# A change to a kernel

A Trainium2 kernel in raw Bass. Each change is traced through the code before it is run; then its result is given, and at the end why.

## The inputs

From the reference program:

~~~python
kernel_name = 'mk_early_fusion_d1_tok_img1024_r4_cbb99f'
~~~

The reference program's inputs, by name, type and shape:

~~~text
x: float32 [8, 3, 128, 128]
txt: float32 [8, 128, 256]
L0_tok_ln1_g: float32 [768]
L0_tok_ln1_b: float32 [768]
L0_tok_W: float32 [768, 256]
L0_tok_b: float32 [256]
L0_tok_ln2_g: float32 [256]
L0_tok_ln2_b: float32 [256]
L0_attn_norm_g: float32 [256]
L0_attn_norm_b: float32 [256]
L0_attn_Wq: float32 [256, 1024]
L0_attn_Wkv: float32 [256, 2048]
L0_attn_q_scale: float32 [64]
L0_attn_k_scale: float32 [64]
L0_attn_null_kv: float32 [16, 4, 64]
L0_attn_Wout: float32 [1024, 256]
L0_ffn_W_up: float32 [1024, 256]
L0_ffn_W_down: float32 [256, 1024]
L0_ffn_W_q: float32 [512, 256]
L0_ffn_keys: float32 [4, 64, 2, 64]
L0_ffn_down_embed: float32 [1024, 256]
L0_ffn_up_embed: float32 [1024, 256]
~~~

## The kernel

This version passes the check below. Parts that the changes do not touch are left out, as marked.

~~~python
from contextlib import ExitStack
import concourse.bass as bass
from concourse import mybir
B, TXT, DIM = 8, 128, 256
GRID, PATCH, CH = 8, 16, 3
NPATCH = GRID * GRID
PDIM = CH * PATCH * PATCH
N = NPATCH + TXT
P = 128
TILES = B * N // P
GROUPS = 4
TPG = TILES // GROUPS
TOK = TPG * P
HEADS, DH, NULL = 16, 64, 2
PAIRS = HEADS // 2
INNER = HEADS * DH
QB = N // 2
KA = QB + NULL
KEYS = N + NULL
SC = KA + KEYS
VAT = 3 * QB
DC = DIM // P
PC = PDIM // P
FF = 1024
FC = FF // P
RH, RN, NKEY, TOPK = 4, 64, 64, 8
EXPERTS = 1024
EX = EXPERTS // NKEY
EC = EXPERTS // P
SEL_LEN = 37
EPS = 1e-5
BIG = 3.0e38
def build_program(nc, patches, txt, ln1_g, ln1_b, tokW, tok_b, ln2_g, ln2_b, norm_g, norm_b, Wq, Wkv,
                  q_scale, k_scale, null_k, null_v, Wout, WupT, WdownT, WrT, keysT, downT, upE, out):
    fp32, fp16, u32 = mybir.dt.float32, mybir.dt.float16, mybir.dt.uint32
    ALU = mybir.AluOpType
    ACT = mybir.ActivationFunctionType
    AX = mybir.AxisListType
    ctx = ExitStack()
    with ctx:
        phase = ExitStack()
        def sb(name, shape, dt=fp32):
            return ctx.enter_context(nc.sbuf_tensor(name, shape, dt))
        def tmp(name, shape, dt=fp32):
            return phase.enter_context(nc.sbuf_tensor(name, shape, dt))
        def sem(name):
            return ctx.enter_context(nc.semaphore(name))
        ln1g_sb = sb("ln1g_sb", [P, PC])
        ln1b_sb = sb("ln1b_sb", [P, PC])
        rows_sb = sb("rows_sb", [P, 3, DIM])
# ... lines 51 to 59 left out
        ident = sb("ident", [P, P])
        qk_raw = sb("qk_raw", [P, 2])
        qks = sb("qks", [P, 1])
        half = sb("half", [P, 16])
# ... lines 64 to 72 left out
        hid = sb("hid", [P, TILES, DIM])
# ... lines 74 to 76 left out
        def early(*shape):
            n = 1
            for k in shape:
                n *= k
            taken[0] += n
            v = scratch[:, taken[0] - n:taken[0]]
            return v if len(shape) == 1 else v.rearrange("p (a b) -> p a b", b=shape[1])
        pat = early(GROUPS, PDIM)
        tokW_sb = early(PC, DIM)
        pn = early(PDIM)
        pT = early(PC, P)
        tk = early(DIM)
        tk2 = early(DIM)
        tk3 = early(DIM)
        anorm = early(TPG, DIM)
        xhat = early(TPG, DIM)
        Wq_sb = tmp("Wq_sb", [P, DC, INNER])
        Wkv_sb = tmp("Wkv_sb", [P, DC, 2 * INNER])
        dist = tmp("dist", [QB, SC])
        slope = tmp("slope", [QB, HEADS])
        st = tmp("st", [P, 6, 6])
        mv = tmp("mv", [P, 6, 2])
        rstd = tmp("rstd", [P, 6])
        aT_all = tmp("aT_all", [P, DC, TILES * P])
        xnT_all = tmp("xnT_all", [P, DC, TILES * P])
        aT = tmp("aT", [P, DC, TOK])
# ... lines 103 to 110 left out
        V = tmp("V", [KA, 2, 4, P])
        pbias = tmp("pbias", [QB, 2, SC])
        S = tmp("S", [QB, 2, SC])
# ... lines 114 to 118 left out
        O = tmp("O", [QB, 2, 4, P])
# ... lines 120 to 158 left out
        phase.close()
        psum = ctx.enter_context(nc.psum_tensor("psum", [P, 8 * 512], fp32))
        bank = [psum[:, i * 512:(i + 1) * 512] for i in range(8)]
        ld_pat, ld_tok, ld_attn, ld_misc, ld_ffn, ld_txt, st_out = map(sem, (
            "ld_pat", "ld_tok", "ld_attn", "ld_misc", "ld_ffn", "ld_txt", "st_out"))
        c_ident, c_pool, c_spread, c_bias, c_qks, c_null, c_nullT, c_nullk = map(sem, (
            "c_ident", "c_pool", "c_spread", "c_bias", "c_qks", "c_null", "c_nullT", "c_nullk"))
        t_stats, t_rstd, t_norm, t_tr, t_pT, t_mm, t_bias, t_out = map(sem, (
            "t_stats", "t_rstd", "t_norm", "t_tr", "t_pT", "t_mm", "t_bias", "t_out"))
        g_stats, g_rstd, g_norm, g_tr, g_T, g_slot, g_slotv = map(sem, (
            "g_stats", "g_rstd", "g_norm", "g_tr", "g_T", "g_slot", "g_slotv"))
        a_qk, a_raw, a_v, a_sq, a_ss, a_rn, a_qkn, a_trq, a_trk, a_bias, a_qT, a_kT, a_nk, a_V, a_nv = map(sem, (
            "a_qk", "a_raw", "a_v", "a_sq", "a_ss", "a_rn", "a_qkn", "a_trq", "a_trk", "a_bias", "a_qT", "a_kT", "a_nk",
            "a_V", "a_nv"))
# ... lines 173 to 183 left out
        def wait_alone(engine, semaphore, value, name):
            engine.wait_ge(semaphore, value)
            engine.sem_inc(passed[name])
        def steps(engine, step):
            step(-1, 1, True, True, False, False)
            step(0, 0, True, True, True, False)
            with engine.Fori(0, TILES // 2 - 2) as tt:
                for k in range(1, 3):
                    step(tt * 2 + k, k % 2, True, True, True, True)
            step(TILES - 3, 1, True, True, True, True)
            step(TILES - 2, 0, False, True, True, True)
            step(TILES - 1, 1, False, False, True, True)
            step(TILES, 0, False, False, False, True)
        block = ctx.enter_context(nc.Block())
        @block.sync
        def _(sp):
            sp.dma_start(pat[:], patches.rearrange("(g p) d -> p g d", p=P)).then_inc(ld_pat, 16)
            sp.dma_start(tokW_sb[:], tokW.rearrange("(c p) n -> p c n", p=P)).then_inc(ld_tok, 16)
            sp.dma_start(ln1g_sb[:], ln1_g).then_inc(ld_tok, 16)
            sp.dma_start(ln1b_sb[:], ln1_b).then_inc(ld_tok, 16)
            for k, row in enumerate((tok_b, ln2_g, ln2_b)):
                sp.dma_start(rows_sb[:, k, :], row).then_inc(ld_tok, 16)
            for g in range(GROUPS):
                sp.dma_start(hid[NPATCH:P, TPG * g, :], txt[2 * g, 0:NPATCH, :]).then_inc(ld_txt, 16)
                sp.dma_start(hid[0:NPATCH, TPG * g + 1, :], txt[2 * g, NPATCH:TXT, :]).then_inc(ld_txt, 16)
                sp.dma_start(hid[:, TPG * g + 2, :], txt[2 * g + 1, :, :]).then_inc(ld_txt, 16)
            for dst, src in ((qk_raw[:, 0:1], q_scale), (qk_raw[:, 1:2], k_scale),
                             (nullk[:].rearrange("r a d -> r (a d)"), null_k),
                             (nullv[QB:QB + NULL, :], null_v), (ng_sb[:], norm_g), (nb_sb[:], norm_b)):
                sp.dma_start(dst, src).then_inc(ld_misc, 16)
            for dst, src in ((Wq_sb, Wq), (Wkv_sb, Wkv), (Wout_sb, Wout)):
                sp.dma_start(dst[:], src.rearrange("(c p) n -> p c n", p=P)).then_inc(ld_attn, 16)
            for dst, src in ((Wr_sb, WrT), (Wup_sb, WupT), (down_sb, downT), (Wdn_sb, WdownT),
                             (up_sb, upE)):
                sp.dma_start(dst[:], src.rearrange("(c p) n -> p c n", p=P)).then_inc(ld_ffn, 16)
            sp.wait_ge(c_pool, 1)
            sp.dma_start(keyB[0:RN, :, 0:NKEY], keysT[0:RN]).then_inc(ld_ffn, 16)
            sp.dma_start(keyB[RN:P, :, NKEY:P], keysT[RN:P]).then_inc(ld_ffn, 16)
            def store(t):
                sp.wait_ge(f_res, t + 1)
                sp.dma_start(out[bass.ds(t, 1)].rearrange("a p d -> p (a d)"),
                             hid[:, bass.ds(t, 1), :].rearrange("p a d -> p (a d)")).then_inc(st_out, 16)
            def attended(t):
                sp.dma_start(oTs[:], oT[:, :, bass.ds(t * P, P)]).then_inc(f_in, 16)
            sp.wait_ge(a_oT, GROUPS * PAIRS + 1)
            attended(0)
            sp.wait_ge(f_yo, 1)
            attended(1)
            with sp.Fori(0, TILES - 2) as t:
                sp.wait_ge(f_yo, t + 2)
                attended(t + 2)
            with sp.Fori(0, TILES) as t:
                store(t)
            sp.wait_ge(st_out, 16 * TILES)
        @block.gpsimd
        def _(pool):
# ... lines 240 to 271 left out
                           allow_small_or_imprecise_dtypes=True).then_inc(c_pool, 1)
            nc.gpsimd.iota(ioy[:], pattern=[[32, NKEY], [1, TOPK]], base=1, channel_multiplier=0,
                           allow_small_or_imprecise_dtypes=True).then_inc(c_pool, 1)
            wait_alone(pool, c_null, 2, "pool")
            nc.gpsimd.tensor_scalar(nullk_ss[:], nullk_ss[:], 1e-24, None, ALU.max).then_inc(c_null, 1)
            pool.wait_ge(c_null, 3)
            nc.gpsimd.tensor_tensor(nullk_ss[:], nullk_ss[:], half[0:2 * PAIRS, 0:2], ALU.pow).then_inc(c_null, 1)
            def inv_norms(n):
                wait_alone(pool, a_ss, n + 1, "pool")
                nc.gpsimd.tensor_scalar(rn[:], ss[:], 1e-24, None, ALU.max).then_inc(a_rn, 1)
                pool.wait_ge(a_rn, 2 * n + 1)
                nc.gpsimd.tensor_tensor(rn[:], rn[:], half[:, 0:4 * TPG], ALU.pow).then_inc(a_rn, 1)
                wait_alone(pool, a_rn, 2 * n + 2, "pool")
            def null_keys(n, m, s):
                for b in range(2):
                    nc.gpsimd.tensor_copy(kT[:, s, b, QB:KA], nullkT[:, bass.ds(m, 1), :].rearrange("p a n -> p (a n)")).then_inc(a_nk, 1)
                wait_alone(pool, a_nk, 2 * n + 2, "pool")
            def null_values(n, m, s):
                for b in range(2):
                    nc.gpsimd.tensor_copy(V[QB:KA, s, 2 * b, :], nullv[QB:KA, bass.ds(m * P, P)]).then_inc(a_nv, 1)
                wait_alone(pool, a_nv, 2 * n + 2, "pool")
            def pair_bias(n, m, hh):
                nc.gpsimd.tensor_tensor(pbias[:, hh, :], dist[:], slope[:, bass.ds(m * 2 + hh, 1)].broadcast_to([QB, SC]),
                                        ALU.mult).then_inc(a_bias, 1)
            with pool.Fori(0, GROUPS) as g:
                for k in range(2):
                    wait_alone(pool, t_stats, g * 7 + (3, 5)[k], "pool")
                    nc.gpsimd.tensor_scalar(rstd[:, k:k + 1], mv[:, k, 1:2], EPS, None, ALU.add).then_inc(t_rstd, 1)
                    pool.wait_ge(t_rstd, g * 4 + 2 * k + 1)
                    nc.gpsimd.tensor_tensor(rstd[:, k:k + 1], rstd[:, k:k + 1], half[:, 0:1], ALU.pow).then_inc(t_rstd, 1)
                for k in range(2):
                    wait_alone(pool, g_stats, g * 12 + 6 * (k + 1), "pool")
                    rs = rstd[:, TPG * k:TPG * (k + 1)]
                    nc.gpsimd.tensor_scalar(rs, mv[:, TPG * k:TPG * (k + 1), 1], EPS, None, ALU.add).then_inc(g_rstd, 1)
                    pool.wait_ge(g_rstd, g * 4 + 2 * k + 1)
                    nc.gpsimd.tensor_tensor(rs, rs, half[:, 0:TPG], ALU.pow).then_inc(g_rstd, 1)
            pool.wait_ge(c_bias, HEADS)
            pool.wait_ge(c_nullT, 2)
            pool.wait_ge(ld_misc, 96)
            inv_norms(0)
            inv_norms(1)
# ... lines 313 to 326 left out
            def group(n0, last):
                with pool.Fori(0, PAIRS // 2 - 1) as j:
                    for s in range(2):
                        pair(n0 + j * 2 + s, s, j * 2 + (s + 1), True)
                pair(n0 + (PAIRS - 2), 0, PAIRS - 1, not last)
                if not last:
                    pair(n0 + (PAIRS - 1), 1, 0, True)
# ... lines 334 to 336 left out
            def ffn_norm(t):
                wait_alone(pool, f_stats, 2 * t + 2, "pool")
                nc.gpsimd.tensor_scalar(frs[:], fmv[:, 1:2], EPS, None, ALU.add).then_inc(f_rstd, 1)
                pool.wait_ge(f_rstd, 2 * t + 1)
                nc.gpsimd.tensor_tensor(frs[:], frs[:], half[:, 0:1], ALU.pow).then_inc(f_rstd, 1)
            def probabilities(t, h):
                if not isinstance(t, int) or t > 0:
                    pool.wait_ge(f_sil, 4 * t + h - 3)
                nc.gpsimd.tensor_tensor(
                    pxy[:, h], exn[:, h, :].unsqueeze(2).broadcast_to([P, EX, NKEY]),
                    epx[:, RH * EX + h * NKEY:RH * EX + (h + 1) * NKEY].unsqueeze(1).broadcast_to([P, EX, NKEY]),
                    ALU.mult).then_inc(f_px, 1)
            def add_head(t, h):
                pool.wait_ge(f_wh, 4 * t + h + 1)
                if h >= 2:
                    pool.wait_ge(f_sum, 3 * t + h - 1)
                elif not isinstance(t, int) or t > 0:
                    pool.wait_ge(f_trw, t)
                a = wh[:, 0, :] if h == 1 else wsum[:]
                nc.gpsimd.tensor_tensor(wsum[:], a, wh[:, h % 2, :], ALU.add).then_inc(f_sum, 1)
            def step(t, slot, a, b, c, d):
                if c:
# ... lines 359 to 369 left out
            steps(pool, step)
        @block.vector
        def _(dve):
            dve.wait_ge(ld_misc, 96)
            nc.vector.tensor_tensor(qks[:], qk_raw[:, 0:1], qk_raw[:, 1:2], ALU.mult).then_inc(c_qks, 1)
            nc.vector.tensor_tensor(nullk_sq[:], nullk[:], nullk[:], ALU.mult).then_inc(c_null, 1)
            dve.wait_ge(c_qks, 1)
            nc.vector.tensor_scalar(qks[:], qks[:], -8.0, None, ALU.mult).then_inc(c_qks, 1)
            dve.wait_ge(c_null, 1)
            nc.vector.tensor_reduce(nullk_ss[:], nullk_sq[:], axis=AX.X, op=ALU.add).then_inc(c_null, 1)
            dve.wait_ge(ld_pat, 16)
            dve.wait_ge(ld_tok, 96)
            dve.wait_ge(ld_txt, 16 * 3 * GROUPS)
            with dve.Fori(0, GROUPS) as g:
                x = pat[:, bass.ds(g, 1), :].rearrange("p a d -> p (a d)")
                for k in range(2):
                    nc.vector.bn_stats(st[:, k, :], x[:, k * (PDIM // 2):(k + 1) * (PDIM // 2)]).then_inc(t_stats, 1)
                wait_alone(dve, t_stats, g * 7 + 2, "dve")
                nc.vector.bn_aggr(mv[:, 0, :], st[:, 0:2, :]).then_inc(t_stats, 1)
                dve.wait_ge(t_rstd, g * 4 + 2)
                nc.vector.tensor_scalar(pn[:], x, mv[:, 0, 0:1], rstd[:, 0:1], ALU.subtract, ALU.mult).then_inc(t_norm, 1)
                dve.wait_ge(t_mm, g + 1)
                nc.vector.tensor_tensor(tk[:], bank[2][:, 0:DIM], rows_sb[:, 0, :], ALU.add).then_inc(t_bias, 1)
                dve.wait_ge(t_bias, g + 1)
                nc.vector.bn_stats(st[:, 2, :], tk[:]).then_inc(t_stats, 1)
                wait_alone(dve, t_stats, g * 7 + 4, "dve")
                nc.vector.bn_aggr(mv[:, 1, :], st[:, 2, :]).then_inc(t_stats, 1)
                dve.wait_ge(t_rstd, g * 4 + 4)
                nc.vector.tensor_scalar(tk2[:], tk[:], mv[:, 1, 0:1], rstd[:, 1:2], ALU.subtract, ALU.mult).then_inc(t_stats, 1)
                dve.wait_ge(t_stats, g * 7 + 6)
                nc.vector.tensor_tensor(tk3[:], tk2[:], rows_sb[:, 1, :], ALU.mult).then_inc(t_stats, 1)
                dve.wait_ge(t_stats, g * 7 + 7)
                for lo, tile in ((0, 0), (NPATCH, 1)):
                    dst = hid[lo:lo + NPATCH, bass.ds(g * TPG + tile, 1), :].rearrange("p a d -> p (a d)")
                    nc.vector.tensor_tensor(dst, tk3[lo:lo + NPATCH, :], rows_sb[lo:lo + NPATCH, 2, :],
                                            ALU.add).then_inc(t_out, 1)
                wait_alone(dve, t_out, g * 2 + 2, "dve")
                hg = hid[:, bass.ds(g * TPG, TPG), :]
                for k, (src, dst) in enumerate(((hg, anorm), (anorm, xhat))):
                    if k == 1:
                        dve.wait_ge(g_norm, g * 6 + 3)
                    for t in range(TPG):
                        nc.vector.bn_stats(st[:, TPG * k + t, :], src[:, t, :]).then_inc(g_stats, 1)
                    for t in range(TPG):
                        wait_alone(dve, g_stats, g * 12 + 6 * k + 1 + t, "dve")
                        nc.vector.bn_aggr(mv[:, TPG * k + t, :], st[:, TPG * k + t, :]).then_inc(g_stats, 1)
                    dve.wait_ge(g_rstd, g * 4 + 2 * k + 2)
                    for t in range(TPG):
                        nc.vector.tensor_scalar(dst[:, t, :], src[:, t, :], mv[:, TPG * k + t, 0:1],
                                                rstd[:, TPG * k + t:TPG * k + t + 1], ALU.subtract,
                                                ALU.mult).then_inc(g_norm, 1)
            dve.wait_ge(c_null, 4)
            nc.vector.tensor_tensor(nullk[:], nullk[:], nullk_ss[:].unsqueeze(2).broadcast_to([2 * PAIRS, 2, DH]),
                                    ALU.mult).then_inc(c_nullk, 1)
            def qk_norms(n):
                dve.wait_ge(a_sq, n + 1)
                nc.vector.tensor_reduce(ss[:], sq.rearrange("p (a d) -> p a d", d=DH), axis=AX.X,
                                        op=ALU.add).then_inc(a_ss, 1)
            def qk_scale(n, s):
                dve.wait_ge(a_rn, 2 * n + 2)
                x = qk[:, s, :].rearrange("p (a d) -> p a d", d=DH)
                nc.vector.tensor_tensor(x, x, rn[:].unsqueeze(2).broadcast_to([P, 4 * TPG, DH]),
                                        ALU.mult).then_inc(a_qkn, 1)
            def row_min(n, u):
                b, hh = divmod(u, 2)
# ... lines 435 to 444 left out
            def of_head(x, s, u):
                b, hh = divmod(u, 2)
                return x[:, s, 4 * b:4 * b + 4].rearrange("p (q h) -> p q h", h=2)[:, :, hh:hh + 1]
            def probs_copy(n, u, s):
                dve.wait_ge(a_trp, 4 * n + u + 1)
                nc.vector.reciprocal(of_head(rrec, s, u), of_head(rowsum, s, u)).then_inc(a_rec, 1)
                nc.vector.tensor_copy(pTs[:, u % 2, 0:2 * QB], bank[5 + u % 2][0:KA, 0:2 * QB]).then_inc(a_pT, 1)
                nc.vector.tensor_copy(pTs[0:QB, u % 2, 2 * QB:3 * QB],
                                      bank[5 + u % 2][0:QB, 2 * QB:3 * QB]).then_inc(a_pT, 1)
            def out_scale(n, u, s):
                b, hh = divmod(u, 2)
                dve.wait_ge(a_rec, 4 * n + u + 1)
                dve.wait_ge(a_pv, 4 * n + u + 1)
                nc.vector.tensor_tensor(O[:, s, 2 * b:2 * b + 2, hh * DH:(hh + 1) * DH],
                                        bank[5 + u % 2][0:QB, VAT:VAT + 2 * DH].rearrange("p (q d) -> p q d", d=DH),
                                        of_head(rrec, s, u).broadcast_to([QB, 2, DH]), ALU.mult).then_inc(a_on, 1)
            def operands(g):
                for dst, src in ((aT, aT_all), (xnT, xnT_all)):
                    nc.vector.tensor_copy(dst[:], src[:, :, bass.ds(g * TOK, TOK)]).then_inc(g_slot, 1)
            def operand_v(g):
                nc.vector.tensor_copy(aTv[:], aT_all[:, :, bass.ds(g * TOK, TOK)]).then_inc(g_slotv, 1)
# ... lines 466 to 522 left out
            def ffn_norm(t):
                dve.wait_ge(f_rstd, 2 * t + 2)
                nc.vector.tensor_scalar(fn[:], hid[:, bass.ds(t, 1), :].rearrange("p a d -> p (a d)"), fmv[:, 0:1],
                                        frs[:], ALU.subtract, ALU.mult).then_inc(f_norm, 1)
            def gates(t, slot, h):
                dve.wait_ge(f_px, 4 * t + h + 1)
                if h == 0:
                    dve.wait_ge(f_dot, 2 * t + 2)
                x = pxy[:, h].rearrange("p x y -> p (x y)")
                nc.vector.tensor_tensor(x, dot[:, slot, :], x, ALU.mult).then_inc(f_gate, 1)
# ... lines 533 to 543 left out
                def sel(ins):
                    ins.then_inc(f_sel, 1)
                    done[0] += 1
                    return done[0]
                def after(k):
                    wait_alone(dve, f_sel, (t + 1) * SEL_LEN + k, "dve")
# ... lines 550 to 644 left out
            def last_expert(t):
                wait_alone(dve, f_wsil, t + 1, "dve")
                if not isinstance(t, int) or t > 0:
                    wait_alone(dve, f_last, 2 * t, "dve")
                nc.vector.tensor_tensor_reduce(out=cand2[:].rearrange("p h a b -> p (h a b)"), in0=wsil[:], in1=chov[:].rearrange("p h a b -> p (h a b)"),
                                               scale=1.0, scalar=0.0, op0=ALU.mult, op1=ALU.add,
                                               accum_out=wlast[:]).then_inc(f_last, 1)
            def add_last(t):
                dve.wait_ge(f_sum, 3 * t + 3)
                nc.vector.tensor_tensor(wsum[:, EXPERTS - 1:EXPERTS], wsum[:, EXPERTS - 1:EXPERTS], wlast[:],
                                        ALU.add).then_inc(f_last, 1)
            def finish(t):
                dve.wait_ge(f_y, t + 1)
                x = hid[:, bass.ds(t, 1), :].rearrange("p a d -> p (a d)")
                nc.vector.tensor_tensor(x, x, bank[7][:, 0:DIM], ALU.add).then_inc(f_res, 1)
            ffn_hid(0)
            ffn_norm(0)
            steps(dve, step)
        @block.scalar
        def _(ac):
            ac.wait_ge(ld_tok, 96)
            ac.wait_ge(ld_misc, 96)
            def raw(n, k, s):
                cnt = (4 * P, 2 * P)[k]
                ac.wait_ge(a_qk, 2 * n + k + 1)
                nc.scalar.copy(qk[:, s, 4 * P * k:4 * P * k + cnt], bank[k][:, 0:cnt]).then_inc(a_raw, 1)
            def squares(n, s):
                ac.wait_ge(a_raw, 2 * n + 2)
                nc.scalar.activation(sq, qk[:, s, :], ACT.Square).then_inc(a_sq, 1)
# ... lines 674 to 681 left out
            def qk_copies(n, s):
                ac.wait_ge(a_trq, n + 1)
                nc.scalar.activation(qT[:, s, :], bank[0][:, 0:TOK], ACT.Copy, scale=qks[:]).then_inc(a_qT, 1)
                ac.wait_ge(a_trk, n + 1)
                src = bank[1][:, 0:TOK].rearrange("p (b n) -> p b n", b=2)
                nc.scalar.copy(kT[:, s, :, 0:QB], src[:, :, 0:QB]).then_inc(a_kT, 1)
                nc.scalar.copy(kT[:, s, :, KA:KEYS], src[:, :, QB:N]).then_inc(a_kT, 1)
            def v_copy(n, s):
                ac.wait_ge(a_v, n + 1)
                nc.scalar.copy(V[0:QB, s].rearrange("p c d -> p (c d)"), bank[2][0:QB, :]).then_inc(a_V, 1)
            def pair(n, g, m, s, c1, c2, c3):
# ... lines 693 to 709 left out
                dst = oT[:, bass.ds(m, 1), bass.ds(g * TOK, TOK)].rearrange("p a n -> p (a n)")
                nc.scalar.copy(dst, bank[7][:, 0:TOK]).then_inc(a_oT, 1)
            ac.sem_inc(a_oT)
            ac.wait_ge(c_qks, 2)
            with ac.Fori(0, GROUPS) as g:
                ac.wait_ge(t_tr, g + 1)
                for c in range(PC):
                    nc.scalar.activation(pT[:, c, :], bank[c // 4][:, (c % 4) * P:(c % 4 + 1) * P], ACT.Identity,
                                         bias=ln1b_sb[:, c:c + 1], scale=ln1g_sb[:, c:c + 1]).then_inc(t_pT, 1)
                for c in range(DC):
                    ac.wait_ge(g_tr, g * 4 + c + 1)
                    nc.scalar.copy(aT_all[:, c, bass.ds(g * TOK, TOK)], bank[3 + c][:, 0:TOK]).then_inc(g_T, 1)
                for c in range(DC):
                    ac.wait_ge(g_tr, g * 4 + 2 + c + 1)
                    nc.scalar.activation(xnT_all[:, c, bass.ds(g * TOK, TOK)], bank[5 + c][:, 0:TOK], ACT.Identity,
                                         bias=nb_sb[:, c:c + 1], scale=ng_sb[:, c:c + 1]).then_inc(g_T, 1)
            ac.wait_ge(c_nullT, 1)
            nc.scalar.copy(nullkT[:].rearrange("p m n -> p (m n)"), bank[7][:, 0:2 * PAIRS]).then_inc(c_nullT, 1)
            for k in range(2):
                raw(0, k, 0)
# ... lines 730 to 755 left out
            def fT_copy(t, slot):
                ac.wait_ge(f_trf, t + 1)
                nc.scalar.copy(fT[:, slot].rearrange("p c n -> p (c n)"), bank[6][:, DIM:2 * DIM]).then_inc(f_fT, 1)
            def rq_copy(t):
                ac.wait_ge(f_rq, t + 1)
                nc.scalar.copy(rqT[:].rearrange("p c n -> p (c n)"), bank[4][:]).then_inc(f_rqT, 1)
            def sim_copy(t, slot):
                ac.wait_ge(f_simp, t + 1)
                nc.scalar.copy(sim[:, slot].rearrange("p a h k -> p (a h k)"), bank[5][:]).then_inc(f_sim, 1)
            def dot_copy(t, slot, k):
                ac.wait_ge(f_dotp, 2 * t + k + 1)
                nc.scalar.copy(dot[:, slot, k * 512:(k + 1) * 512], bank[6 + k][:]).then_inc(f_dot, 1)
            def dense_silu(t, slot):
                for k in range(2):
                    ac.wait_ge(f_up, 2 * t + k + 1)
                    nc.scalar.activation(act[:, slot, 4 * k:4 * k + 4, :].rearrange("p c n -> p (c n)"), bank[4 + k][:],
                                         ACT.Silu).then_inc(f_act, 1)
            def silu(t, h):
                ac.wait_ge(f_gate, 4 * t + h + 1)
                if h >= 2:
                    ac.wait_ge(f_wh, 4 * t + h - 1)
                nc.scalar.activation(gsil[:, h % 2].rearrange("p x y -> p (x y)"),
                                     pxy[:, h].rearrange("p x y -> p (x y)"), ACT.Silu).then_inc(f_sil, 1)
            def w_copies(t):
                ac.wait_ge(f_trw, t + 1)
                for k in range(2):
                    nc.scalar.copy(wT[:, 4 * k:4 * k + 4, :].rearrange("p c n -> p (c n)"), bank[4 + k][:]).then_inc(f_wT, 1)
            def step(t, slot, a, b, c, d):
# ... lines 784 to 803 left out
                if b:
                    dot_copy(t + 1, other, 1)
                    ac.wait_ge(f_trn, t + 2)
                    nc.scalar.copy(nrT[:].rearrange("r h n -> r (h n)"),
                                   bank[7][0:NKEY + EX, 0:DIM].bitcast(fp16)).then_inc(f_nrT, 1)
                    dense_silu(t + 1, other)
                    ac.wait_ge(f_pcz, t + 2)
                    ac.wait_ge(f_dot, 2 * t + 4)
                    nc.scalar.activation(wsil[:], pcz[:].rearrange("p h c -> p (h c)"), ACT.Silu,
                                         scale=dot[:, other, EXPERTS - 1:EXPERTS]).then_inc(f_wsil, 1)
            fT_copy(0, 0)
            rq_copy(0)
# ... lines 816 to 818 left out
        def _(pe):
            mm = nc.tensor.matmul
            pe.wait_ge(c_ident, 1)
            pe.wait_ge(ld_tok, 96)
            with pe.Fori(0, GROUPS) as g:
                pe.wait_ge(t_norm, g + 1)
                for c in range(PC):
                    last = nc.tensor.transpose(bank[c // 4][:, (c % 4) * P:(c % 4 + 1) * P], pn[:, c * P:(c + 1) * P], ident[:])
                last.then_inc(t_tr, 1)
                pe.wait_ge(t_pT, PC * g + PC)
                for c in range(PC):
                    last = mm(bank[2][:, 0:DIM], pT[:, c, :], tokW_sb[:, c, :], start=(c == 0), stop=(c == PC - 1))
                last.then_inc(t_mm, 1)
                for k, src in enumerate((anorm, xhat)):
                    pe.wait_ge(g_norm, g * 6 + 3 * k + 3)
                    for c in range(DC):
                        for t in range(TPG):
                            last = nc.tensor.transpose(bank[3 + 2 * k + c][:, t * P:(t + 1) * P],
                                                       src[:, t, c * P:(c + 1) * P], ident[:])
                        last.then_inc(g_tr, 1)
            pe.wait_ge(c_nullk, 1)
            nc.tensor.transpose(bank[7][:, 0:2 * PAIRS], nullk[:].rearrange("r a d -> r (a d)"),
                                ident[0:2 * PAIRS, 0:2 * PAIRS]).then_inc(c_nullT, 1)
            pe.wait_ge(ld_attn, 48)
            def project_qk(n, m, tiles):
                for t in tiles:
# ... lines 845 to 851 left out
            def project_v(n, m, blocks):
                for b in blocks:
                    for c in range(DC):
                        last = mm(bank[2][0:QB, b * P:(b + 1) * P], aTv[:, c, b * QB:(b + 1) * QB],
                                  Wkv_sb[:, c, bass.ds(m * P + INNER, P)], start=(c == 0), stop=(c == DC - 1))
                if b == 3:
                    last.then_inc(a_v, 1)
# ... lines 859 to 866 left out
            def probs_T(n, u):
                pe.wait_ge(a_pr, 8 * n + 2 * u + 2)
                pe.wait_ge(a_on, 4 * n + u + 1)
                for k, (at, cnt) in enumerate(((0, KA), (KA, KA), (2 * KA, QB))):
                    last = nc.tensor.transpose(bank[5 + u % 2][0:cnt, k * QB:(k + 1) * QB],
                                               probs[:, u % 2, at:at + cnt], ident[0:QB, 0:QB])
                last.then_inc(a_trp, 1)
# ... lines 874 to 893 left out
            def min_raw(n):
                return 2 * n + 4 if not isinstance(n, int) or n < GROUPS * PAIRS - 1 else 2 * n + 2
            def out_T(n, s):
                pe.wait_ge(a_oT, n + 1)
                pe.wait_ge(a_on, 4 * n + 6)
                for c in range(4):
                    last = nc.tensor.transpose(bank[7][:, c * QB:(c + 1) * QB], O[:, s, c, :], ident[0:QB, 0:QB])
                last.then_inc(a_tro, 1)
            def first_scores(n, u, s):
                if u == 0:
                    pe.wait_ge(a_qT, n + 1)
                    pe.wait_ge(a_kT, 2 * n + 2)
                    pe.wait_ge(a_nk, 2 * n + 2)
                scores(n, u, s)
# ... lines 908 to 969 left out
            def out_projection(t):
                pe.wait_ge(f_in, 16 * t + 16)
                for c in range(PAIRS):
                    last = mm(bank[6][:, 0:DIM], oTs[:, c, :], Wout_sb[:, c, :], start=(c == 0), stop=(c == PAIRS - 1))
                last.then_inc(f_yo, 1)
            def f_T(t):
                pe.wait_ge(f_norm, t + 1)
                for c in range(DC):
                    last = nc.tensor.transpose(bank[6][:, DIM + c * P:DIM + (c + 1) * P], fn[:, c * P:(c + 1) * P], ident[:])
                last.then_inc(f_trf, 1)
            def retrieval_q(t, slot):
                pe.wait_ge(f_fT, t + 1)
                for j in range(RH):
                    for c in range(DC):
                        last = mm(bank[4][:, j * P:(j + 1) * P], Wr_sb[:, c, j * P:(j + 1) * P], fT[:, slot, c, :],
                                  start=(c == 0), stop=(c == DC - 1))
                last.then_inc(f_rq, 1)
            def expert_dots(t, slot, k):
                for c in range(DC):
                    last = mm(bank[6 + k][:], fT[:, slot, c, :], down_sb[:, c, k * 512:(k + 1) * 512],
                              start=(c == 0), stop=(c == DC - 1))
                last.then_inc(f_dotp, 1)
            def key_scores(t):
                pe.wait_ge(f_rqT, t + 1)
                for j in range(RH):
                    last = mm(bank[5][:, j * P:(j + 1) * P], rqT[:, j, :], keyB[:, j, :], start=True, stop=True)
                last.then_inc(f_simp, 1)
            def dense_up(t, slot, k):
                for j in range(4):
                    f = 4 * k + j
                    for c in range(DC):
                        last = mm(bank[4 + k][:, j * P:(j + 1) * P], Wup_sb[:, c, f * P:(f + 1) * P], fT[:, slot, c, :],
                                  start=(c == 0), stop=(c == DC - 1))
                last.then_inc(f_up, 1)
            def count_less_rank(t, h):
                for k in range(2):
                    last = mm(bank[2 * (h % 2) + k][:], nrT[:, h, :], spread[:, k * 512:(k + 1) * 512], start=True,
                              stop=True)
                last.then_inc(f_dif, 1)
# ... lines 1009 to 1068 left out
_INS = ("patches", "txt", "ln1_g", "ln1_b", "tokW", "tok_b", "ln2_g", "ln2_b", "norm_g", "norm_b", "Wq", "Wkv",
        "q_scale", "k_scale", "null_k", "null_v", "Wout", "WupT", "WdownT", "WrT", "keysT", "downT", "upE")
def kernel(**inputs):
# ... lines 1072 to 1075 left out
    def rows(v):
        return np.broadcast_to(v[None, :], (P, v.shape[0]))
    def by_feature(v):
        return v.reshape(-1, P).T
    null = a["L0_attn_null_kv"].reshape(PAIRS, 2, NULL, 2, DH)
    laid = {
# ... lines 1082 to 1087 left out
        "q_scale": np.tile(a["L0_attn_q_scale"], 2)[:, None], "k_scale": np.tile(a["L0_attn_k_scale"], 2)[:, None],
# ... lines 1089 to 1097 left out
    for name in _INS:
        arrays[name] = np.ascontiguousarray(laid[name])
        args.append(nc.dram_tensor(name, arrays[name].shape, mybir.dt.from_np(arrays[name].dtype),
                                   kind="ExternalInput").ap())
    out = nc.dram_tensor("out", (B, N, DIM), mybir.dt.float32, kind="ExternalOutput").ap()
# ... lines 1103 to 1106 left out
~~~

## The check

Each version is built for the chip and then run in the instruction-level simulator with its race detector on. The run must end, and the outputs must be finite and agree with the reference within bounds. A version can fail by a data race, a semaphore race, a deadlock, NaN or inf, wrong values, a read of memory that it has not written, or a refusal by the build. The simulator fills memory that was never written with NaN and refuses most reads of bytes that still belong to an earlier tile.

## Change 1, to the kernel above

~~~diff
--- before.py
+++ after.py
@@ -80,23 +80,25 @@
                 n *= k
             taken[0] += n
             v = scratch[:, taken[0] - n:taken[0]]
-            return v if len(shape) == 1 else v.rearrange("p (a b) -> p a b", b=shape[1])
+            if len(shape) == 2:
+                v = v.rearrange("p (a b) -> p a b", b=shape[1])
+            elif len(shape) == 3:
+                v = v.rearrange("p (a b c) -> p a b c", b=shape[1], c=shape[2])
+            return v
         pat = early(GROUPS, PDIM)
         tokW_sb = early(PC, DIM)
-        pn = early(PDIM)
-        pT = early(PC, P)
-        tk = early(DIM)
-        tk2 = early(DIM)
-        tk3 = early(DIM)
-        anorm = early(TPG, DIM)
-        xhat = early(TPG, DIM)
+        pT = early(2, PC, P)
+        tk = early(GROUPS, DIM)
+        anorm = early(2, TPG, DIM)
+        xhat = early(2, TPG, DIM)
+        p_st, p_mv, p_rs = early(GROUPS, 2, 6), early(GROUPS, 2), early(GROUPS)
+        t_st, t_mv, t_rs = early(GROUPS, 6), early(GROUPS, 2), early(GROUPS)
+        g_st, g_mv = early(GROUPS, TPG, 6), early(GROUPS, TPG, 2)
+        g_rs, g_rs2, g_mr = early(GROUPS, TPG), early(GROUPS, TPG), early(GROUPS, TPG)
         Wq_sb = tmp("Wq_sb", [P, DC, INNER])
         Wkv_sb = tmp("Wkv_sb", [P, DC, 2 * INNER])
         dist = tmp("dist", [QB, SC])
         slope = tmp("slope", [QB, HEADS])
-        st = tmp("st", [P, 6, 6])
-        mv = tmp("mv", [P, 6, 2])
-        rstd = tmp("rstd", [P, 6])
         aT_all = tmp("aT_all", [P, DC, TILES * P])
         xnT_all = tmp("xnT_all", [P, DC, TILES * P])
         aT = tmp("aT", [P, DC, TOK])
@@ -159,14 +161,16 @@
         phase.close()
         psum = ctx.enter_context(nc.psum_tensor("psum", [P, 8 * 512], fp32))
         bank = [psum[:, i * 512:(i + 1) * 512] for i in range(8)]
-        ld_pat, ld_tok, ld_attn, ld_misc, ld_ffn, ld_txt, st_out = map(sem, (
-            "ld_pat", "ld_tok", "ld_attn", "ld_misc", "ld_ffn", "ld_txt", "st_out"))
+        ld_pat = [sem(f"ld_pat{g}") for g in range(GROUPS)]
+        ld_rows = [sem(f"ld_rows{k}") for k in range(2)]
+        ld_tok, ld_attn, ld_misc, ld_ffn, ld_txt, st_out = map(sem, (
+            "ld_tok", "ld_attn", "ld_misc", "ld_ffn", "ld_txt", "st_out"))
         c_ident, c_pool, c_spread, c_bias, c_qks, c_null, c_nullT, c_nullk = map(sem, (
             "c_ident", "c_pool", "c_spread", "c_bias", "c_qks", "c_null", "c_nullT", "c_nullk"))
-        t_stats, t_rstd, t_norm, t_tr, t_pT, t_mm, t_bias, t_out = map(sem, (
-            "t_stats", "t_rstd", "t_norm", "t_tr", "t_pT", "t_mm", "t_bias", "t_out"))
-        g_stats, g_rstd, g_norm, g_tr, g_T, g_slot, g_slotv = map(sem, (
-            "g_stats", "g_rstd", "g_norm", "g_tr", "g_T", "g_slot", "g_slotv"))
+        p_stats, p_rstd, p_norm, t_tr, t_pT, t_mm, t_bias, t_stats, t_rstd, t_out = map(sem, (
+            "p_stats", "p_rstd", "p_norm", "t_tr", "t_pT", "t_mm", "t_bias", "t_stats", "t_rstd", "t_out"))
+        g_stats, g_rstd, g_norm, g_xhat, g_tr, g_T, g_slot, g_slotv = map(sem, (
+            "g_stats", "g_rstd", "g_norm", "g_xhat", "g_tr", "g_T", "g_slot", "g_slotv"))
         a_qk, a_raw, a_v, a_sq, a_ss, a_rn, a_qkn, a_trq, a_trk, a_bias, a_qT, a_kT, a_nk, a_V, a_nv = map(sem, (
             "a_qk", "a_raw", "a_v", "a_sq", "a_ss", "a_rn", "a_qkn", "a_trq", "a_trk", "a_bias", "a_qT", "a_kT", "a_nk",
             "a_V", "a_nv"))
@@ -197,12 +201,14 @@
         block = ctx.enter_context(nc.Block())
         @block.sync
         def _(sp):
-            sp.dma_start(pat[:], patches.rearrange("(g p) d -> p g d", p=P)).then_inc(ld_pat, 16)
-            sp.dma_start(tokW_sb[:], tokW.rearrange("(c p) n -> p c n", p=P)).then_inc(ld_tok, 16)
-            sp.dma_start(ln1g_sb[:], ln1_g).then_inc(ld_tok, 16)
-            sp.dma_start(ln1b_sb[:], ln1_b).then_inc(ld_tok, 16)
+            for g in range(GROUPS):
+                sp.dma_start(pat[:, g, :], patches[g * P:(g + 1) * P, :]).then_inc(ld_pat[g], 16)
+                if g == 0:
+                    sp.dma_start(ln1g_sb[:], ln1_g).then_inc(ld_rows[0], 16)
+                    sp.dma_start(ln1b_sb[:], ln1_b).then_inc(ld_rows[0], 16)
+                    sp.dma_start(tokW_sb[:], tokW.rearrange("(c p) n -> p c n", p=P)).then_inc(ld_tok, 16)
             for k, row in enumerate((tok_b, ln2_g, ln2_b)):
-                sp.dma_start(rows_sb[:, k, :], row).then_inc(ld_tok, 16)
+                sp.dma_start(rows_sb[:, k, :], row).then_inc(ld_rows[1], 16)
             for g in range(GROUPS):
                 sp.dma_start(hid[NPATCH:P, TPG * g, :], txt[2 * g, 0:NPATCH, :]).then_inc(ld_txt, 16)
                 sp.dma_start(hid[0:NPATCH, TPG * g + 1, :], txt[2 * g, NPATCH:TXT, :]).then_inc(ld_txt, 16)
@@ -272,7 +278,24 @@
                            allow_small_or_imprecise_dtypes=True).then_inc(c_pool, 1)
             nc.gpsimd.iota(ioy[:], pattern=[[32, NKEY], [1, TOPK]], base=1, channel_multiplier=0,
                            allow_small_or_imprecise_dtypes=True).then_inc(c_pool, 1)
-            wait_alone(pool, c_null, 2, "pool")
+            def rstd(var, dst, before, done, scale=1.0, eps=EPS):
+                pool.wait_ge(*before)
+                nc.gpsimd.tensor_scalar(dst, var, scale, eps, ALU.mult, ALU.add).then_inc(done[0], 1)
+                pool.wait_ge(done[0], done[1])
+                nc.gpsimd.tensor_tensor(dst, dst, half[:, 0:dst.shape[-1]], ALU.pow).then_inc(done[0], 1)
+            for g in range(GROUPS):
+                rstd(p_mv[:, g, 1:2], p_rs[:, g:g + 1], (p_stats, 3 * g + 3), (p_rstd, 2 * g + 1))
+            for g in range(GROUPS):
+                rstd(t_mv[:, g, 1:2], t_rs[:, g:g + 1], (t_stats, 2 * g + 2), (t_rstd, 2 * g + 1))
+            for g in range(GROUPS):
+                var, mean = (g_mv[:, g, :, k:k + 1].rearrange("p t a -> p (t a)") for k in (1, 0))
+                rstd(var, g_rs[:, g], (g_stats, 6 * g + 6), (g_rstd, 6 * g + 1))
+                rstd(var, g_rs2[:, g], (g_stats, 6 * g + 6), (g_rstd, 6 * g + 3), 1.0 + EPS, EPS * EPS)
+                pool.wait_ge(g_rstd, 6 * g + 4)
+                nc.gpsimd.tensor_tensor(g_mr[:, g], g_rs2[:, g], mean, ALU.mult).then_inc(g_rstd, 1)
+                pool.wait_ge(g_rstd, 6 * g + 5)
+                nc.gpsimd.tensor_scalar(g_mr[:, g], g_mr[:, g], -1.0, None, ALU.mult).then_inc(g_rstd, 1)
+            pool.wait_ge(c_null, 2)
             nc.gpsimd.tensor_scalar(nullk_ss[:], nullk_ss[:], 1e-24, None, ALU.max).then_inc(c_null, 1)
             pool.wait_ge(c_null, 3)
             nc.gpsimd.tensor_tensor(nullk_ss[:], nullk_ss[:], half[0:2 * PAIRS, 0:2], ALU.pow).then_inc(c_null, 1)
@@ -293,18 +316,6 @@
             def pair_bias(n, m, hh):
                 nc.gpsimd.tensor_tensor(pbias[:, hh, :], dist[:], slope[:, bass.ds(m * 2 + hh, 1)].broadcast_to([QB, SC]),
                                         ALU.mult).then_inc(a_bias, 1)
-            with pool.Fori(0, GROUPS) as g:
-                for k in range(2):
-                    wait_alone(pool, t_stats, g * 7 + (3, 5)[k], "pool")
-                    nc.gpsimd.tensor_scalar(rstd[:, k:k + 1], mv[:, k, 1:2], EPS, None, ALU.add).then_inc(t_rstd, 1)
-                    pool.wait_ge(t_rstd, g * 4 + 2 * k + 1)
-                    nc.gpsimd.tensor_tensor(rstd[:, k:k + 1], rstd[:, k:k + 1], half[:, 0:1], ALU.pow).then_inc(t_rstd, 1)
-                for k in range(2):
-                    wait_alone(pool, g_stats, g * 12 + 6 * (k + 1), "pool")
-                    rs = rstd[:, TPG * k:TPG * (k + 1)]
-                    nc.gpsimd.tensor_scalar(rs, mv[:, TPG * k:TPG * (k + 1), 1], EPS, None, ALU.add).then_inc(g_rstd, 1)
-                    pool.wait_ge(g_rstd, g * 4 + 2 * k + 1)
-                    nc.gpsimd.tensor_tensor(rs, rs, half[:, 0:TPG], ALU.pow).then_inc(g_rstd, 1)
             pool.wait_ge(c_bias, HEADS)
             pool.wait_ge(c_nullT, 2)
             pool.wait_ge(ld_misc, 96)
@@ -370,6 +381,61 @@
             steps(pool, step)
         @block.vector
         def _(dve):
+            def patch_stats(g):
+                dve.wait_ge(ld_pat[g], 16)
+                for k in range(2):
+                    nc.vector.bn_stats(p_st[:, g, k, :], pat[:, g, k * (PDIM // 2):(k + 1) * (PDIM // 2)]).then_inc(p_stats, 1)
+                dve.wait_ge(p_stats, 3 * g + 2)
+                nc.vector.bn_aggr(p_mv[:, g, :], p_st[:, g]).then_inc(p_stats, 1)
+            def patch_norm(g):
+                dve.wait_ge(p_rstd, 2 * g + 2)
+                nc.vector.tensor_scalar(pat[:, g, :], pat[:, g, :], p_mv[:, g, 0:1], p_rs[:, g:g + 1], ALU.subtract,
+                                        ALU.mult).then_inc(p_norm, 1)
+            def token_stats(g):
+                dve.wait_ge(t_mm, g + 1)
+                nc.vector.tensor_tensor(tk[:, g, :], bank[6 + g % 2][:, 0:DIM], rows_sb[:, 0, :], ALU.add).then_inc(t_bias, 1)
+                dve.wait_ge(t_bias, g + 1)
+                nc.vector.bn_stats(t_st[:, g, :], tk[:, g, :]).then_inc(t_stats, 1)
+                dve.wait_ge(t_stats, 2 * g + 1)
+                nc.vector.bn_aggr(t_mv[:, g, :], t_st[:, g, :]).then_inc(t_stats, 1)
+            def token_norm(g):
+                x = tk[:, g, :]
+                dve.wait_ge(t_rstd, 2 * g + 2)
+                nc.vector.tensor_scalar(x, x, t_mv[:, g, 0:1], t_rs[:, g:g + 1], ALU.subtract, ALU.mult).then_inc(t_out, 1)
+                dve.wait_ge(t_out, 4 * g + 1)
+                nc.vector.tensor_tensor(x, x, rows_sb[:, 1, :], ALU.mult).then_inc(t_out, 1)
+                dve.wait_ge(t_out, 4 * g + 2)
+                for lo, tile in ((0, 0), (NPATCH, 1)):
+                    nc.vector.tensor_tensor(hid[lo:lo + NPATCH, TPG * g + tile, :], tk[lo:lo + NPATCH, g, :],
+                                            rows_sb[lo:lo + NPATCH, 2, :], ALU.add).then_inc(t_out, 1)
+                dve.wait_ge(t_out, 4 * g + 4)
+                for t in range(TPG):
+                    nc.vector.bn_stats(g_st[:, g, t, :], hid[:, TPG * g + t, :]).then_inc(g_stats, 1)
+                for t in range(TPG):
+                    dve.wait_ge(g_stats, 6 * g + 1 + t)
+                    nc.vector.bn_aggr(g_mv[:, g, t, :], g_st[:, g, t, :]).then_inc(g_stats, 1)
+            def block_norm(g):
+                dve.wait_ge(g_rstd, 6 * g + 2)
+                if g >= 2:
+                    dve.wait_ge(g_tr, 4 * (g - 2) + 2)
+                for t in range(TPG):
+                    nc.vector.tensor_scalar(anorm[:, g % 2, t, :],
+                                            hid[:, TPG * g + t, :], g_mv[:, g, t, 0:1], g_rs[:, g, t:t + 1],
+                                            ALU.subtract, ALU.mult).then_inc(g_norm, 1)
+            for g in range(GROUPS + 1):
+                if g < GROUPS:
+                    patch_stats(g)
+                if g > 0:
+                    patch_norm(g - 1)
+            dve.wait_ge(ld_rows[1], 16 * 3)
+            dve.wait_ge(ld_txt, 16 * 3 * GROUPS)
+            for g in range(GROUPS + 2):
+                if g < GROUPS:
+                    token_stats(g)
+                if 0 < g <= GROUPS:
+                    token_norm(g - 1)
+                if g > 1:
+                    block_norm(g - 2)
             dve.wait_ge(ld_misc, 96)
             nc.vector.tensor_tensor(qks[:], qk_raw[:, 0:1], qk_raw[:, 1:2], ALU.mult).then_inc(c_qks, 1)
             nc.vector.tensor_tensor(nullk_sq[:], nullk[:], nullk[:], ALU.mult).then_inc(c_null, 1)
@@ -377,47 +443,6 @@
             nc.vector.tensor_scalar(qks[:], qks[:], -8.0, None, ALU.mult).then_inc(c_qks, 1)
             dve.wait_ge(c_null, 1)
             nc.vector.tensor_reduce(nullk_ss[:], nullk_sq[:], axis=AX.X, op=ALU.add).then_inc(c_null, 1)
-            dve.wait_ge(ld_pat, 16)
-            dve.wait_ge(ld_tok, 96)
-            dve.wait_ge(ld_txt, 16 * 3 * GROUPS)
-            with dve.Fori(0, GROUPS) as g:
-                x = pat[:, bass.ds(g, 1), :].rearrange("p a d -> p (a d)")
-                for k in range(2):
-                    nc.vector.bn_stats(st[:, k, :], x[:, k * (PDIM // 2):(k + 1) * (PDIM // 2)]).then_inc(t_stats, 1)
-                wait_alone(dve, t_stats, g * 7 + 2, "dve")
-                nc.vector.bn_aggr(mv[:, 0, :], st[:, 0:2, :]).then_inc(t_stats, 1)
-                dve.wait_ge(t_rstd, g * 4 + 2)
-                nc.vector.tensor_scalar(pn[:], x, mv[:, 0, 0:1], rstd[:, 0:1], ALU.subtract, ALU.mult).then_inc(t_norm, 1)
-                dve.wait_ge(t_mm, g + 1)
-                nc.vector.tensor_tensor(tk[:], bank[2][:, 0:DIM], rows_sb[:, 0, :], ALU.add).then_inc(t_bias, 1)
-                dve.wait_ge(t_bias, g + 1)
-                nc.vector.bn_stats(st[:, 2, :], tk[:]).then_inc(t_stats, 1)
-                wait_alone(dve, t_stats, g * 7 + 4, "dve")
-                nc.vector.bn_aggr(mv[:, 1, :], st[:, 2, :]).then_inc(t_stats, 1)
-                dve.wait_ge(t_rstd, g * 4 + 4)
-                nc.vector.tensor_scalar(tk2[:], tk[:], mv[:, 1, 0:1], rstd[:, 1:2], ALU.subtract, ALU.mult).then_inc(t_stats, 1)
-                dve.wait_ge(t_stats, g * 7 + 6)
-                nc.vector.tensor_tensor(tk3[:], tk2[:], rows_sb[:, 1, :], ALU.mult).then_inc(t_stats, 1)
-                dve.wait_ge(t_stats, g * 7 + 7)
-                for lo, tile in ((0, 0), (NPATCH, 1)):
-                    dst = hid[lo:lo + NPATCH, bass.ds(g * TPG + tile, 1), :].rearrange("p a d -> p (a d)")
-                    nc.vector.tensor_tensor(dst, tk3[lo:lo + NPATCH, :], rows_sb[lo:lo + NPATCH, 2, :],
-                                            ALU.add).then_inc(t_out, 1)
-                wait_alone(dve, t_out, g * 2 + 2, "dve")
-                hg = hid[:, bass.ds(g * TPG, TPG), :]
-                for k, (src, dst) in enumerate(((hg, anorm), (anorm, xhat))):
-                    if k == 1:
-                        dve.wait_ge(g_norm, g * 6 + 3)
-                    for t in range(TPG):
-                        nc.vector.bn_stats(st[:, TPG * k + t, :], src[:, t, :]).then_inc(g_stats, 1)
-                    for t in range(TPG):
-                        wait_alone(dve, g_stats, g * 12 + 6 * k + 1 + t, "dve")
-                        nc.vector.bn_aggr(mv[:, TPG * k + t, :], st[:, TPG * k + t, :]).then_inc(g_stats, 1)
-                    dve.wait_ge(g_rstd, g * 4 + 2 * k + 2)
-                    for t in range(TPG):
-                        nc.vector.tensor_scalar(dst[:, t, :], src[:, t, :], mv[:, TPG * k + t, 0:1],
-                                                rstd[:, TPG * k + t:TPG * k + t + 1], ALU.subtract,
-                                                ALU.mult).then_inc(g_norm, 1)
             dve.wait_ge(c_null, 4)
             nc.vector.tensor_tensor(nullk[:], nullk[:], nullk_ss[:].unsqueeze(2).broadcast_to([2 * PAIRS, 2, DH]),
                                     ALU.mult).then_inc(c_nullk, 1)
@@ -662,8 +687,6 @@
             steps(dve, step)
         @block.scalar
         def _(ac):
-            ac.wait_ge(ld_tok, 96)
-            ac.wait_ge(ld_misc, 96)
             def raw(n, k, s):
                 cnt = (4 * P, 2 * P)[k]
                 ac.wait_ge(a_qk, 2 * n + k + 1)
@@ -710,19 +733,36 @@
                 dst = oT[:, bass.ds(m, 1), bass.ds(g * TOK, TOK)].rearrange("p a n -> p (a n)")
                 nc.scalar.copy(dst, bank[7][:, 0:TOK]).then_inc(a_oT, 1)
             ac.sem_inc(a_oT)
-            ac.wait_ge(c_qks, 2)
-            with ac.Fori(0, GROUPS) as g:
-                ac.wait_ge(t_tr, g + 1)
-                for c in range(PC):
-                    nc.scalar.activation(pT[:, c, :], bank[c // 4][:, (c % 4) * P:(c % 4 + 1) * P], ACT.Identity,
-                                         bias=ln1b_sb[:, c:c + 1], scale=ln1g_sb[:, c:c + 1]).then_inc(t_pT, 1)
+            def both_norms(g):
+                ac.wait_ge(g_rstd, 6 * g + 6)
+                if g >= 2:
+                    ac.wait_ge(g_tr, 4 * (g - 2) + 4)
+                for t in range(TPG):
+                    nc.scalar.activation(xhat[:, g % 2, t, :], hid[:, TPG * g + t, :], ACT.Identity,
+                                         bias=g_mr[:, g, t:t + 1], scale=g_rs2[:, g, t:t + 1]).then_inc(g_xhat, 1)
+            def inputs_T(g):
                 for c in range(DC):
                     ac.wait_ge(g_tr, g * 4 + c + 1)
-                    nc.scalar.copy(aT_all[:, c, bass.ds(g * TOK, TOK)], bank[3 + c][:, 0:TOK]).then_inc(g_T, 1)
+                    nc.scalar.copy(aT_all[:, c, g * TOK:(g + 1) * TOK], bank[c][:, 0:TOK]).then_inc(g_T, 1)
                 for c in range(DC):
                     ac.wait_ge(g_tr, g * 4 + 2 + c + 1)
-                    nc.scalar.activation(xnT_all[:, c, bass.ds(g * TOK, TOK)], bank[5 + c][:, 0:TOK], ACT.Identity,
+                    nc.scalar.activation(xnT_all[:, c, g * TOK:(g + 1) * TOK], bank[2 + c][:, 0:TOK], ACT.Identity,
                                          bias=nb_sb[:, c:c + 1], scale=ng_sb[:, c:c + 1]).then_inc(g_T, 1)
+            ac.wait_ge(ld_rows[0], 16 * 2)
+            for g in range(GROUPS):
+                ac.wait_ge(t_tr, g + 1)
+                if g >= 2:
+                    ac.wait_ge(t_mm, g - 1)
+                for c in range(PC):
+                    nc.scalar.activation(pT[:, g % 2, c, :], bank[2 * (g % 2) + c // 4][:, (c % 4) * P:(c % 4 + 1) * P],
+                                         ACT.Identity, bias=ln1b_sb[:, c:c + 1], scale=ln1g_sb[:, c:c + 1]).then_inc(t_pT, 1)
+            ac.wait_ge(ld_misc, 96)
+            for g in range(GROUPS + 1):
+                if g < GROUPS:
+                    both_norms(g)
+                if g > 0:
+                    inputs_T(g - 1)
+            ac.wait_ge(c_qks, 2)
             ac.wait_ge(c_nullT, 1)
             nc.scalar.copy(nullkT[:].rearrange("p m n -> p (m n)"), bank[7][:, 0:2 * PAIRS]).then_inc(c_nullT, 1)
             for k in range(2):
@@ -819,22 +859,37 @@
         def _(pe):
             mm = nc.tensor.matmul
             pe.wait_ge(c_ident, 1)
-            pe.wait_ge(ld_tok, 96)
-            with pe.Fori(0, GROUPS) as g:
-                pe.wait_ge(t_norm, g + 1)
+            pe.wait_ge(ld_tok, 16)
+            def patches_T(g):
+                pe.wait_ge(p_norm, g + 1)
+                if g >= 2:
+                    pe.wait_ge(t_pT, PC * (g - 1))
                 for c in range(PC):
-                    last = nc.tensor.transpose(bank[c // 4][:, (c % 4) * P:(c % 4 + 1) * P], pn[:, c * P:(c + 1) * P], ident[:])
+                    last = nc.tensor.transpose(bank[2 * (g % 2) + c // 4][:, (c % 4) * P:(c % 4 + 1) * P],
+                                               pat[:, g, c * P:(c + 1) * P], ident[:])
                 last.then_inc(t_tr, 1)
+            def tokens(g):
                 pe.wait_ge(t_pT, PC * g + PC)
+                if g >= 2:
+                    pe.wait_ge(t_bias, g - 1)
                 for c in range(PC):
-                    last = mm(bank[2][:, 0:DIM], pT[:, c, :], tokW_sb[:, c, :], start=(c == 0), stop=(c == PC - 1))
+                    last = mm(bank[6 + g % 2][:, 0:DIM], pT[:, g % 2, c, :], tokW_sb[:, c, :], start=(c == 0),
+                              stop=(c == PC - 1))
                 last.then_inc(t_mm, 1)
-                for k, src in enumerate((anorm, xhat)):
-                    pe.wait_ge(g_norm, g * 6 + 3 * k + 3)
+            for g in range(GROUPS + 1):
+                if g < GROUPS:
+                    patches_T(g)
+                if g > 0:
+                    tokens(g - 1)
+            for g in range(GROUPS):
+                for k, (src, done) in enumerate(((anorm, g_norm), (xhat, g_xhat))):
+                    pe.wait_ge(done, TPG * (g + 1))
+                    if g > 0:
+                        pe.wait_ge(g_T, 4 * (g - 1) + 2 * k + 2)
                     for c in range(DC):
                         for t in range(TPG):
-                            last = nc.tensor.transpose(bank[3 + 2 * k + c][:, t * P:(t + 1) * P],
-                                                       src[:, t, c * P:(c + 1) * P], ident[:])
+                            last = nc.tensor.transpose(bank[2 * k + c][:, t * P:(t + 1) * P],
+                                                       src[:, g % 2, t, c * P:(c + 1) * P], ident[:])
                         last.then_inc(g_tr, 1)
             pe.wait_ge(c_nullk, 1)
             nc.tensor.transpose(bank[7][:, 0:2 * PAIRS], nullk[:].rearrange("r a d -> r (a d)"),
~~~

### Trace

1. Hunks in order.
- `early` takes 3-D shapes. `pn`, `tk2`, `tk3` go. `pT`, `anorm`, `xhat` get two slots and `tk` four. Per-group statistics `p_*`, `t_*`, `g_*` move into `scratch`; `st`, `mv`, `rstd` go.
- New semaphores: `ld_pat[g]`, `ld_rows[0..1]`, `p_stats`, `p_rstd`, `p_norm`, `g_xhat`.
- SP: `pat` loads per group; `ld_tok` counts only `tokW`.
- Pool: unrolled `rstd` calls, `g_rs2`, `g_mr`; the `c_null` steps follow them.
- DVE: pipelined functions; `qks` and `nullk_ss` follow them.
- ACT: `pT` from banks 0-3, `both_norms`, `inputs_T` from banks 0-3.
- PE: patch transposes into banks 0-3, tokens into banks 6/7, `anorm`/`xhat` transposes into banks 0-3.

2. Space and views. TPG = 3, PC = 6, DC = 2, TOK = 384. The old `early` total is 3072+1536+768+768+768+768+768 = 8448 floats. The new one is 3072+1536+1536+1024+1536+1536 = 10240, plus 48+8+4+24+8+4+72+24+36 = 228, so 10468. The size of `scratch` is in lines 74-76, which are left out. `p_st[:, g]` is [P,2,6], matching the old `st[:, 0:2, :]`. The `var` view is [P,3] with step 2, and `half[:, 0:3]` fits in 16 columns.

3. Loads. Does every reader wait for a full count? Each `ld_pat[g]` has one DMA and is waited at 16. `ld_rows[0]` has two DMAs and ACT waits 32. `ld_rows[1]` has three and DVE waits 48. PE waits `ld_tok` 16. ACT's `ld_misc` 96 now stands before `inputs_T`, the first reader of `nb_sb` and `ng_sb`. The Trainium skill, "DMA: Bandwidth & Descriptors", states that only the full increment means landed data; each of these waits is the total.

4. Patch stage. `p_stats` rises 3 per group. DVE waits 2, 5, 8, 11 before `bn_aggr`; Pool waits 3, 6, 9, 12. Could group g+1 fill a count? Its `bn_stats` are issued on DVE after `bn_aggr(g)`, and one engine feeds the semaphore. `patch_norm(g)` waits `p_rstd` 2g+2 and rewrites `pat[:, g]` in place. Its readers `bn_stats(g)` are done, by the chain `p_stats` 3g+3 to Pool to `p_rstd`. PE waits `p_norm` g+1 before reading `pat`.

5. Banks 0-3 and `pT`. The PE order is T0, T1, tok0, T2, tok1, T3, tok2, tok3. T2 reuses banks 0/1 and waits `t_pT` 6, all six reads of group 0. T3 waits 12 for banks 2/3. ACT group 0 reads banks 0/1 while T1 writes banks 2/3, which are disjoint. ACT at g=2 rewrites `pT` slot 0 after `t_mm` 1 (tok0 complete), and at g=3 after `t_mm` 2. tok3 waits `t_pT` 24, so the later transposes into banks 0-3 follow every ACT read of them.

6. Banks 6/7. tok2 writes bank 6 after `t_bias` 1, DVE's read of tok0. tok3 writes bank 7 after `t_bias` 2. DVE reads bank 6 for group 0 while tok1 writes bank 7. Each group opens with `start=(c == 0)`. Can the null-key transpose into bank 7 meet `token_stats(3)`? It waits `c_nullk` 1, incremented by a DVE instruction behind `dve.wait_ge(t_bias, 4)`, which settles the order.

7. Token stage. `t_stats` rises 2 per group: DVE waits 2g+1, Pool 2g+2. `t_out` rises 4 per group: waits 1, 2, 4 for g=0 and 13, 14, 16 for g=3. The in-place writes to `tk` are each waited. The `hid` halves are disjoint from the text DMAs, which are awaited at `ld_txt` 192. `g_stats` rises 6 per group. `bn_aggr` t waits 6g+1+t, met by `bn_stats` t, since the three `bn_stats` precede the aggregates; the old code used the same counts with its own base.

8. Pool order against DVE order: is there a cycle? Pool runs all four `t` calls before any `g` call. DVE runs ts0, ts1, tn0, ts2, tn1, bn0, ts3, tn2, bn1, tn3, and so on. `block_norm(0)` comes at loop index 2, because of `if g > 1: block_norm(g - 2)`, and it begins with `dve.wait_ge(g_rstd, 6 * g + 2)`, which is `g_rstd` >= 2.
Only Pool's third loop increments `g_rstd`. That loop is reached after the second loop ends, whose last call is `rstd(t_mv[:, 3, 1:2], ..., (t_stats, 8), ...)`, starting with `pool.wait_ge(t_stats, 8)`.
`t_stats` is incremented only in `token_stats`. After ts0, ts1 and ts2 it stands at 6. The values 7 and 8 come from `token_stats(3)`, at loop index 3, behind `block_norm(0)` in DVE's stream.
So DVE stands at `g_rstd` >= 2 with the value 0, and Pool stands at `t_stats` >= 8 with the value 6. Neither semaphore has another incrementer in the printed lines. Each engine has one instruction stream, as the Trainium skill, "Trainium Architecture — The Big Picture", describes, so neither passes its wait. This is a two-engine cycle on every schedule.

9. Is that point reached without an earlier stop? Pool's patch loop needs `p_stats` 12, given by `patch_stats(3)`. Before it DVE needs `p_rstd` 2 and 4 for pn0 and pn1, which Pool gives at `p_stats` 3 and 6. ts2 needs `t_mm` 3: tok2 needs `t_pT` 18, `t_bias` 1 and, before it, T3 with `p_norm` 4, all available. tn0 and tn1 need `t_rstd` 2 and 4, given at `t_stats` 2 and 4. Pool's preamble, lines 240-271, is left out. Every printed wait up to `block_norm(0)` can be met.

10. State at the stop. PE finishes tok3 (`t_bias` 2 holds) and waits `g_norm` 3. ACT finishes the four `pT` groups and waits `g_rstd` 6 in `both_norms(0)`. SP ends up at `a_oT`. No engine remains to move `t_stats` or `g_rstd`.

11. Remaining places, never executed.
- `g_rstd` rises 6 per group. The second `rstd` waits 6g+3, and later waits are 6g+4, 6g+5, 6g+6; the counts agree.
- `anorm` slot reuse waits `g_tr` 4(g-2)+2, `xhat` slot reuse 4(g-2)+4. PE waits `g_T` 4(g-1)+2k+2 before rewriting banks 2k and 2k+1.
- Algebra: `anorm` has mean 0 and variance v/(v+e). The second norm multiplies by (v/(v+e)+e)^-0.5, for a total scale of (v(1+e)+e²)^-0.5, assuming `half` holds the -0.5 that the old use as a reciprocal root implies. `g_rs2` and `g_mr` match this.
- Pool operands are all SBUF, so that rule is kept.

12. Weighing. Steps 3 to 7 and 9 found the accesses before the stop ordered, with no race to precede it. The growth of `scratch` by 2020 floats per partition cannot be judged from the printed lines, so a refusal at build remains possible only there. The cycle of step 8 is certain on every schedule: DVE at `g_rstd` >= 2 in `block_norm(0)`, Pool at `t_stats` >= 8 before its group loop. The forecast is a deadlock.

Verdict before the run: it deadlocks (chance of passing: 2 in 100).

### Result

The version deadlocked.

~~~text
DeadlockException: Deadlock detected!
simulate(): machine quiescent with 63 timeline(s) still parked — deadlock:
  core 0 I-1004: parked on SemWait { wait: SyncWait { sync_type: semaphore, id: 131, ant_name: Some("g_rstd"), wait_mode: sem_ge_imm, wait_value: Some(2), wait_reg: None }, receive_overhead_ns: 7 }
  core 0 I-216: parked on SemWait { wait: SyncWait { sync_type: semaphore, id: 127, ant_name: Some("t_stats"), wait_mode: sem_ge_imm, wait_value: Some(8), wait_reg: None }, receive_overhead_ns: 35 }
[cut]
~~~

## Trying a fix

Step 8 found this cycle: I-1004, parked on `g_rstd` 2, fits DVE in `block_norm(0)`; I-216, parked on `t_stats` 8, fits Pool's last token call. The list is cut. Pool must serve group g-1 after token call g, the order DVE asks; DVE's pipeline stays.

~~~diff
--- before.py
+++ after.py
@@ -286,7 +286,10 @@
             for g in range(GROUPS):
                 rstd(p_mv[:, g, 1:2], p_rs[:, g:g + 1], (p_stats, 3 * g + 3), (p_rstd, 2 * g + 1))
+            def token_rstd(g):
+                rstd(t_mv[:, g, 1:2], t_rs[:, g:g + 1], (t_stats, 2 * g + 2), (t_rstd, 2 * g + 1))
+            token_rstd(0)
             for g in range(GROUPS):
-                rstd(t_mv[:, g, 1:2], t_rs[:, g:g + 1], (t_stats, 2 * g + 2), (t_rstd, 2 * g + 1))
-            for g in range(GROUPS):
+                if g + 1 < GROUPS:
+                    token_rstd(g + 1)
                 var, mean = (g_mv[:, g, :, k:k + 1].rearrange("p t a -> p (t a)") for k in (1, 0))
                 rstd(var, g_rs[:, g], (g_stats, 6 * g + 6), (g_rstd, 6 * g + 1))
~~~

Pool now runs t0, t1, G0, t2, G1, t3, G2, G3. G0 needs `g_stats` 6 from `token_norm(0)`, which precedes `block_norm(0)`; its `g_rstd` 2 then frees `token_stats(3)`, and `t_stats` 8 follows. Each semaphore keeps its own count sequence, so no number changes. The stages behind the stop run for the first time: left-out waits before banks 0-3 are reused, and the larger `scratch` use, could hide a second fault. The printed waits agree, so passing is likely. Chance of passing: 85 in 100.

The patched version passed the check.

The pass bears out the interleaving: the waits behind the old stop, run here for the first time, could all be met, and the outputs agreed with the reference; the patched version was not run on a chip. The patch cures the fault and keeps the pipeline. The order that the try says Pool must keep is one of several that work: by the printed waits, only token call 3 had to move behind group 0's work. Delaying `block_norm` by one loop index on DVE would also break the cycle (not run).

## Why change 1 failed

The rule that decides the case comes from the code: each engine goes through its waits in written order, so the orders of two engines that serve each other must leave no cycle, in which each waits for an increment that stands behind the other's wait. Before the change both ran a loop over groups with the same order inside it, and neither asked for a later group's count before finishing the current one.

A chip would hang as well (not run): the Trainium skill, "Debugging Trainium Hangs", lists waits that cannot be satisfied as a cause of hangs.

The trace in hindsight. Step 8 decided it, and the run bore it out. The totals 8448, 10468 and 2020 recount correctly.

Three points rested on left-out lines. Step 2's doubt over `scratch` is settled for the check, since the kernel built and ran, and the patched version passed with the larger layout. Step 9's unseen Pool preamble did not block, since Pool reached its last token call. Step 11 assumed -0.5 in `half`; the patched version keeps `g_rs2` and `g_mr` and met the reference in the simulator. Step 10's PE and ACT stops fall outside the printed part of the message.

To carry over. When one engine's stages are skewed into a software pipeline, write out the helper engine's wait order beside it. Check that no helper wait needs, directly or through another engine, an increment issued after a wait that the helper itself must satisfy later.
